# A change to a kernel

A Trainium2 kernel in Tile for eight cores. Each change is traced through the code before it is run; then its result is given, and at the end why.

## The inputs

From the reference program:

~~~python
kernel_name = 'mk_conv_seq_d2_conv_nchw192_r2_2932e1'
~~~

The reference program's inputs, by name, type and shape, before any split over the cores:

~~~text
x: bfloat16 [8, 96, 64, 64]
L0_conv_router_w: bfloat16 [4, 96]
L0_conv_router_b: bfloat16 [4]
L0_conv_fc1_w: bfloat16 [4, 192, 96]
L0_conv_fc1_b: bfloat16 [4, 192]
L0_conv_fc2_w: bfloat16 [4, 96, 192]
L0_conv_fc2_b: bfloat16 [4, 96]
L0_conv_scale: bfloat16 [1]
L1_conv_gamma: bfloat16 [96]
L1_conv_beta: bfloat16 [96]
L1_conv_W_in: bfloat16 [96, 384]
L1_conv_conv_w: bfloat16 [192, 4]
L1_conv_conv_b: bfloat16 [192]
L1_conv_W_xproj: bfloat16 [192, 38]
L1_conv_W_dt: bfloat16 [6, 192]
L1_conv_b_dt: bfloat16 [192]
L1_conv_A_log: bfloat16 [192, 16]
L1_conv_D: bfloat16 [192]
L1_conv_W_out: bfloat16 [192, 96]
~~~

## The kernel

This version passes the check below. Parts that the changes do not touch are left out, as marked.

~~~python
import concourse.bass as bass
import concourse.tile as tile
from concourse import mybir
from concourse.kernels.custom_comms.mesh import tile_mesh_allgather_device
BF = mybir.dt.bfloat16
F32 = mybir.dt.float32
ALU = mybir.AluOpType
AF = mybir.ActivationFunctionType
AX = mybir.AxisListType
L = 4096
C = 96
E = 4
HID = 192
DI = 192
NS = 16
T = 1024
NCH = L // T
def input_shard_spec():
    return {"x": (("core_a", "core_b", "hbm"), None, None, None)}
def kernel(tc, ins, outs):
    nc = tc.nc
    PS = bass.MemoryType.PSUM
    DR = bass.MemoryType.DRAM
    out = outs[0]
    from contextlib import ExitStack
    with ExitStack() as es:
        cst = es.enter_context(tc.tile_pool(name="cst", bufs=1))
# ... lines 28 to 39 stand in the diff
        nc.vector.memset(idf[:], 1.0)
        nc.gpsimd.affine_select(idf[:], idf[:], pattern=[[-1, 128]], compare_op=ALU.is_equal, fill=0.0, base=0, channel_multiplier=1)
        idb = cst.tile([128, 128], BF, name="idb")
        nc.vector.tensor_copy(idb[:], idf[:])
        xv = ins["x"][0].rearrange("c h w -> c (h w)")
        w1 = ins["L0_conv_fc1_w"]
        w2 = ins["L0_conv_fc2_w"]
        b1 = ins["L0_conv_fc1_b"]
        tmp = sc.tile([128, 4096], BF, name="ct", tag="ct", bufs=2)
        w1n = tmp[:, 0:576].rearrange("p (k c) -> p k c", c=C)
        w2n = tmp[0:96, 576:1344].rearrange("p (k c) -> p k c", c=128)
        b1n = cst.tile([128, 6], BF, name="b1n")
        b1v = b1[:, :].unsqueeze(2)
        for p in range(2):
            for (k, r0, r1, e, h0) in ((3 * p, 0, 128, 2 * p, 0), (3 * p + 1, 0, 64, 2 * p, 128), (3 * p + 1, 64, 128, 2 * p + 1, 128), (3 * p + 2, 0, 128, 2 * p + 1, 0)):
                n = r1 - r0
                nc.scalar.dma_start(w1n[r0:r1, k, :], w1[e, h0:h0 + n, :])
                nc.scalar.dma_start(w2n[:, k, r0:r1], w2[e, :, h0:h0 + n])
                nc.gpsimd.dma_start(b1n[r0:r1, k:k + 1], b1v[e, h0:h0 + n, :])
        w1T = cst.tile([96, 6, 128], BF, name="w1T")
        w2T = cst.tile([128, 8, C], BF, name="w2T")
        nc.vector.memset(w2T[:], 0.0)
        for k in range(6):
            q = pst()
            mm(q[0:96, 0:128], w1n[:, k, :], idb[:])
            nc.scalar.copy(w1T[:, k, :], q[0:96, 0:128])
        for e in range(4):
            kf = 3 * (e // 2) + (0 if e % 2 == 0 else 2)
            kh = 3 * (e // 2) + 1
            q = pst()
            mm(q[:, 0:96], w2n[:, kf, :], idb[0:96, 0:96])
            nc.vector.tensor_copy(w2T[:, 2 * e, :], q[:, 0:96])
            q = pst()
            mm(q[:, 0:96], w2n[:, kh, :], idb[0:96, 0:96])
            s = slice(0, 64) if e % 2 == 0 else slice(64, 128)
            nc.vector.tensor_copy(w2T[s, 2 * e + 1, :], q[s, 0:96])
        b1f = cst.tile([128, 6], F32, name="b1f")
        nc.vector.tensor_copy(b1f[:], b1n[:])
        rwn = cst.tile([4, C], BF, name="rwn")
        nc.gpsimd.dma_start(rwn[:], ins["L0_conv_router_w"][:, :])
        rwT = cst.tile([96, 4], BF, name="rwT")
        q = pst()
        mm(q[0:96, 0:4], rwn[:], idb[0:4, 0:4])
        nc.vector.tensor_copy(rwT[:], q[0:96, 0:4])
        rbb = cst.tile([128, 4], BF, name="rbb")
        nc.gpsimd.dma_start(rbb[:], ins["L0_conv_router_b"][:].partition_broadcast(128))
        scb = cst.tile([128, 1], BF, name="scb")
        nc.gpsimd.dma_start(scb[:], ins["L0_conv_scale"][:].partition_broadcast(128))
        scf = cst.tile([128, 1], F32, name="scf")
        nc.vector.tensor_copy(scf[:], scb[:])
        b2r = cst.tile([1, 4 * C], BF, name="b2r")
        nc.gpsimd.dma_start(b2r[:], ins["L0_conv_fc2_b"][:, :].rearrange("e c -> (e c)").unsqueeze(0))
        ones = cst.tile([1, 128], BF, name="ones")
        nc.vector.memset(ones[:], 1.0)
        win = cst.tile([96, 384], BF, name="win")
        nc.sync.dma_start(win[:], ins["L1_conv_W_in"][:, :])
        cwb = tmp[0:96, 1344:2112].rearrange("p (e k) -> p e k", k=4)
        nc.gpsimd.dma_start(tmp[0:96, 1344:2112], ins["L1_conv_conv_w"][:, :].rearrange("e k -> (e k)").partition_broadcast(96))
        wtF = cst.tile([96, 4, 128], BF, name="wtF")
        wtM = cst.tile([96, 4, 64], BF, name="wtM")
        for k in range(4):
            nc.vector.tensor_tensor(wtF[:, k, :], win[:, 0:128], cwb[:, 0:128, k], ALU.mult)
            nc.vector.tensor_tensor(wtM[:, k, :], win[:, 128:192], cwb[:, 128:192, k], ALU.mult)
        def col(name, src, bc_rows):
            t = cst.tile([128, 1], BF, name=name + "_b")
            for (p0, p1, s0) in bc_rows:
                nc.gpsimd.dma_start(t[p0:p1, :], src[s0:s0 + p1 - p0].unsqueeze(1))
# ... lines 107 to 109 left out
        FR = ((0, 128, 0),)
        MR = ((0, 64, 128), (64, 128, 128))
        cbF = col("cbF", ins["L1_conv_conv_b"], FR)
        cbM = col("cbM", ins["L1_conv_conv_b"], MR)
        bdF = col("bdF", ins["L1_conv_b_dt"], FR)
        bdM = col("bdM", ins["L1_conv_b_dt"], MR)
# ... lines 116 to 118 left out
        nc.gpsimd.dma_start(gmb[:, 0:1], ins["L1_conv_gamma"][:].unsqueeze(1))
        nc.gpsimd.dma_start(gmb[:, 1:2], ins["L1_conv_beta"][:].unsqueeze(1))
        gmf = cst.tile([96, 2], F32, name="gmf")
        nc.vector.tensor_copy(gmf[:], gmb[:])
        dgF = cst.tile([128, 128], BF, name="dgF")
        dgM = cst.tile([128, 128], BF, name="dgM")
        nc.vector.tensor_scalar(dgF[:], idf[:], dF[:], None, ALU.mult)
        nc.vector.tensor_scalar(dgM[:], idf[:], dM[:], None, ALU.mult)
        wx = ins["L1_conv_W_xproj"]
        wxF = cst.tile([128, 38], BF, name="wxF")
        nc.gpsimd.dma_start(wxF[:], wx[0:128, :])
        wxMf = cst.tile([128, 38], BF, name="wxMf")
        wxMr = cst.tile([128, 38], BF, name="wxMr")
        nc.vector.memset(wxMf[:], 0.0)
        nc.vector.memset(wxMr[:], 0.0)
        nc.gpsimd.dma_start(wxMf[0:64, :], wx[128:192, :])
        nc.gpsimd.dma_start(wxMr[64:128, :], wx[128:192, :])
        wdt = ins["L1_conv_W_dt"]
        wdF = cst.tile([6, 128], BF, name="wdF")
        nc.gpsimd.dma_start(wdF[:], wdt[:, 0:128])
        wdMf = cst.tile([6, 128], BF, name="wdMf")
        wdMr = cst.tile([6, 128], BF, name="wdMr")
        nc.vector.memset(wdMf[:], 0.0)
        nc.vector.memset(wdMr[:], 0.0)
        nc.gpsimd.dma_start(wdMf[:, 0:64], wdt[:, 128:192])
        nc.gpsimd.dma_start(wdMr[:, 64:128], wdt[:, 128:192])
        def negA(name, rows):
            t = cst.tile([128, NS], BF, name=name + "_b")
            for (p0, p1, s0) in rows:
                nc.gpsimd.dma_start(t[p0:p1, :], ins["L1_conv_A_log"][s0:s0 + p1 - p0, :])
            f = cst.tile([128, NS], F32, name=name)
            nc.scalar.activation(f[:], t[:], AF.Exp)
            nc.vector.tensor_scalar(f[:], f[:], -1.0, None, ALU.mult)
            return f
        AF_ = negA("AF", FR)
        AM_ = negA("AM", MR)
        dgA = {}
        for X, A_ in (("F", AF_), ("M", AM_)):
            t = cst.tile([128, NS, 128], BF, name="dgA" + X)
            for n in range(NS):
                nc.vector.tensor_scalar(t[:, n, :], idf[:], A_[:, n:n + 1], None, ALU.mult)
            dgA[X] = t
        dgA["R"] = dgA["F"]
        wo = ins["L1_conv_W_out"]
        woF = cst.tile([128, C], BF, name="woF")
        woM = cst.tile([64, C], BF, name="woM")
        nc.gpsimd.dma_start(woF[:], wo[0:128, :])
        nc.gpsimd.dma_start(woM[:], wo[128:192, :])
        nc.vector.tensor_scalar(woF[:], woF[:], 0.5, None, ALU.mult)
        nc.vector.tensor_scalar(woM[:], woM[:], 0.5, None, ALU.mult)
        xn = cst.tile([96, L + 6], BF, name="xn")
        nc.vector.memset(xn[:, 0:3], 0.0)
        nc.vector.memset(xn[:, L + 3:L + 6], 0.0)
        yA = cst.tile([128, L], BF, name="yA")
        yM = cst.tile([128, L], BF, name="yM")
        st = {X: cst.tile([128, NS], BF, name="st" + X) for X in "FMR"}
        x1d = dr.tile([128, L // 128, C], F32, name="x1d")
        zd0 = dr.tile([128, L], BF, name="zd0")
        zd1 = dr.tile([64, L], BF, name="zd1")
        scr = {d: dr.tile([NCH, NS, T], BF, name="scr" + d) for d in "fr"}
        dgd = {d: dr.tile([128, NS, 2, 4, 128], BF, name="dgd" + d) for d in "fr"}
        alls = dr.tile([8, 96, L], BF, name="alls")
        mined = dr.tile([96, L], BF, name="mined")
        zt = sc.tile([128, 2, 2, 4, 128], BF, name="dg", tag="dg", bufs=6)
        nc.vector.memset(zt[:], 0.0)
        for d in "fr":
# ... lines 185 to 295 stand in the diff
        def rv(i0, p, k):
            s = 3 + (L - 1 - i0 - p) + 3 - k
# ... lines 298 to 420 stand in the diff
            if t >= NG:
# ... lines 422 to 430 stand in the diff
            X, i, g = G[t]
            ct = sc.tile([128, 4, 2, 512], BF, name="ct", tag="ct", bufs=2)
# ... lines 433 to 474 stand in the diff
            X, i, g = G[t]
            uT, gT = RES[i]["uT" + X], B[t]["gT"]
            bp = psm.tile([128, 512], F32, name="bp", tag="bp")
            B[t]["bp", k] = bp
            for blk in range(4):
                bs = slice(blk * 128, blk * 128 + 128)
                for (p0, p1, d) in parts(X):
                    w = B[t]["dg", d, k // 2]
                    mm(bp[p0:p1, bs], gT[:, blk, k, p0:p1], w[:, k % 2, 0, blk, :], True, False)
                for (p0, p1, d) in parts(X):
                    w = B[t]["dg", d, k // 2]
                    mm(bp[p0:p1, bs], uT[:, 1, blk, p0:p1], w[:, k % 2, 1, blk, :], False, True)
        def scan(t, k):
# ... lines 488 to 501 stand in the diff
                    bs = slice(blk * 128, blk * 128 + 128)
                    for (p0, p1, d) in parts(X):
                        mm(yp[p0:p1, 0, bs], R["uT" + X][:, 0, blk, p0:p1], R["dc" + d][:, blk, :], False, False)
                if X != "M" and i >= 2:
                    for p in range(2):
                        if X == "F":
                            rhs = yA[:, i * T + p:i * T + p + 1023:2]
                        else:
                            s = L - 1 - i * T - p
# ... lines 511 to 532 stand in the diff
            X, i, g = G[t]
            b = B[t]
            if i < NCH - 1:
                nc.gpsimd.tensor_copy(st[X][:, 4 * g:4 * g + 4], b["h"][:, :, 512])
            hc = sc.tile([128, 4, 512], BF, name="hc", bufs=2)
# ... lines 538 to 549 stand in the diff
                h = sc.tile([128, 4, 514], BF, name="h", bufs=2)
                B[t]["h"] = h
                B[t]["kd"] = kd
                if i == 0:
                    nc.gpsimd.memset(h[:, :, 0:1], 0.0)
# ... lines 555 to 617 stand in the diff
~~~

## The check

Each version is built for the chip and then run in the instruction-level simulator with its race detector on. The run must end, and the outputs must be finite and agree with the reference within bounds. A version can fail by a data race, a semaphore race, a deadlock, NaN or inf, wrong values, a read of memory that it has not written, or a refusal by the build. The simulator fills memory that was never written with NaN and refuses most reads of bytes that still belong to an earlier tile. Tile gives a tile its slot at its first write; tiles of one tag take their slots in the order in which the code first writes them, while other ready work may be reordered; a deadlock over slots is found when the kernel is built.

## Change 1, to the kernel above

~~~diff
--- before.py
+++ after.py
@@ -28,12 +28,12 @@
         wk = es.enter_context(tc.tile_pool(name="wk", bufs=1))
         sc = es.enter_context(tc.tile_pool(name="sc", bufs=2))
         psm = es.enter_context(tc.tile_pool(name="psm", bufs=2, space=PS))
-        psy = es.enter_context(tc.tile_pool(name="psy", bufs=1, space=PS))
+        psy = es.enter_context(tc.tile_pool(name="psy", bufs=2, space=PS))
         dr = es.enter_context(tc.tile_pool(name="dr", bufs=1, space=DR))
         def mm(o, l, r, start=True, stop=True):
             nc.tensor.matmul(o, lhsT=l, rhs=r, start=start, stop=stop)
         def pst():
-            return psm.tile([128, 1024], F32, name="pt", tag="pt")
+            return psm.tile([128, 512], F32, name="pt", tag="pt")
         def lnexp():
             nc.scalar.preload_act_table_set("natural_log_exp_and_others")
         idf = cst.tile([128, 128], F32, name="idf")
@@ -185,111 +185,119 @@
             for g in range(8):
                 nc.sync.dma_start(dgd[d][:, 2 * g:2 * g + 2], zt[:])
         tt = nc.vector.tensor_tensor
-        def moe_pieces(c):
-            S = {}
-            def p0():
-                xs = wk.tile([96, T], BF, name="xs")
-                nc.sync.dma_start(xs[:], xv[:, c * T:(c + 1) * T])
-                S["xs"] = xs
-                lg = pst()
-                lgv = lg[:, 0:32].rearrange("p (j e) -> p j e", e=4)
-                for j in range(8):
-                    mm(lgv[:, j, :], xs[:, j * 128:j * 128 + 128], rwT[:])
-                l = wk.tile([128, 8, 4], F32, name="l")
-                tt(l[:], lgv, rbb[:].unsqueeze(1).broadcast_to([128, 8, 4]), ALU.add)
-                m = wk.tile([128, 6, 8], F32, name="m")
-                tt(m[:, 0], l[:, :, 0], l[:, :, 1], ALU.max)
-                tt(m[:, 1], l[:, :, 0], l[:, :, 1], ALU.min)
-                tt(m[:, 2], l[:, :, 2], l[:, :, 3], ALU.max)
-                tt(m[:, 3], l[:, :, 2], l[:, :, 3], ALU.min)
-                tt(m[:, 4], m[:, 0], m[:, 2], ALU.max)
-                tt(m[:, 5], m[:, 0], m[:, 2], ALU.min)
-                tt(m[:, 1], m[:, 1], m[:, 3], ALU.max)
-                tt(m[:, 5], m[:, 5], m[:, 1], ALU.max)
-                g = wk.tile([128, 8, 4], F32, name="g")
-                d = wk.tile([128, 8, 4], F32, name="d")
-                tt(m[:, 4], m[:, 4], m[:, 5], ALU.add)
-                nc.vector.scalar_tensor_tensor(d[:], m[:, 4].unsqueeze(2).broadcast_to([128, 8, 4]), -0.5, l[:], ALU.mult, ALU.add)
-                tt(g[:], l[:], m[:, 5].unsqueeze(2).broadcast_to([128, 8, 4]), ALU.is_ge)
-                nc.vector.tensor_scalar(g[:], g[:], scf[:], 0.5, ALU.mult, ALU.mult)
-                hid = wk.tile([128, 6, T], BF, name="hid", tag="hid")
-                S["hid"], S["g"] = hid, g
+        def gen_moe(c):
+            xs = wk.tile([96, T], BF, name="xs")
+            nc.sync.dma_start(xs[:], xv[:, c * T:(c + 1) * T])
+            yield
+            yield
+            lg = pst()
+            lgv = lg[:, 0:32].rearrange("p (j e) -> p j e", e=4)
+            for j in range(8):
+                mm(lgv[:, j, :], xs[:, j * 128:j * 128 + 128], rwT[:])
+            yield
+            l = wk.tile([128, 8, 4], F32, name="l")
+            tt(l[:], lgv, rbb[:].unsqueeze(1).broadcast_to([128, 8, 4]), ALU.add)
+            m = wk.tile([128, 6, 8], F32, name="m")
+            tt(m[:, 0], l[:, :, 0], l[:, :, 1], ALU.max)
+            tt(m[:, 1], l[:, :, 0], l[:, :, 1], ALU.min)
+            tt(m[:, 2], l[:, :, 2], l[:, :, 3], ALU.max)
+            tt(m[:, 3], l[:, :, 2], l[:, :, 3], ALU.min)
+            tt(m[:, 4], m[:, 0], m[:, 2], ALU.max)
+            tt(m[:, 5], m[:, 0], m[:, 2], ALU.min)
+            tt(m[:, 1], m[:, 1], m[:, 3], ALU.max)
+            tt(m[:, 5], m[:, 5], m[:, 1], ALU.max)
+            g = wk.tile([128, 8, 4], F32, name="g")
+            d = wk.tile([128, 8, 4], F32, name="d")
+            tt(m[:, 4], m[:, 4], m[:, 5], ALU.add)
+            nc.vector.scalar_tensor_tensor(d[:], m[:, 4].unsqueeze(2).broadcast_to([128, 8, 4]), -0.5, l[:], ALU.mult, ALU.add)
+            tt(g[:], l[:], m[:, 5].unsqueeze(2).broadcast_to([128, 8, 4]), ALU.is_ge)
+            nc.vector.tensor_scalar(g[:], g[:], scf[:], 0.5, ALU.mult, ALU.mult)
+            yield
+            hid = wk.tile([128, 6, T], BF, name="hid", tag="hid")
+            for hf in range(2):
+                hs = slice(hf * 512, hf * 512 + 512)
                 for k in range(6):
                     q = pst()
-                    for hf in range(2):
-                        mm(q[:, hf * 512:hf * 512 + 512], w1T[:, k, :], xs[:, hf * 512:hf * 512 + 512])
-                    nc.scalar.activation(hid[:, k, :], q[:], AF.Gelu, bias=b1f[:, k:k + 1])
-                nc.scalar.activation(d[:], d[:], AF.Tanh)
-                lnexp()
-                nc.vector.scalar_tensor_tensor(g[:], d[:], 1.0, g[:], ALU.add, ALU.mult)
-            def p1():
-                xs, hid, g = S["xs"], S["hid"], S["g"]
-                x1T = wk.tile([128, 8, C], F32, name="x1T")
-                mv = wk.tile([128, 8, 2], F32, name="mv")
-                st6 = wk.tile([128, 8, 6], F32, name="st6")
-                S["x1T"], S["mv"] = x1T, mv
-                for hf in range(2):
-                    ygs = []
-                    for jp in range(2):
-                        q = pst()
-                        for jh in range(2):
-                            j = hf * 4 + jp * 2 + jh
-                            b = jh * 512
-                            js = slice(j * 128, j * 128 + 128)
-                            mm(q[:, b:b + 384], ones[:], b2r[:], True, False)
-                            for e in range(4):
-                                kf = 3 * (e // 2) + (0 if e % 2 == 0 else 2)
-                                kh = 3 * (e // 2) + 1
-                                o = q[:, b + e * 96:b + e * 96 + 96]
-                                mm(o, hid[:, kf, js], w2T[:, 2 * e, :], False, False)
-                                mm(o, hid[:, kh, js], w2T[:, 2 * e + 1, :], False, e == 3)
-                        for jh in range(2):
-                            j = hf * 4 + jp * 2 + jh
-                            b = jh * 512
-                            yg = wk.tile([128, 4, C], BF, name="yg", bufs=4)
-                            tt(yg[:], q[:, b:b + 384].rearrange("p (e c) -> p e c", c=C), g[:, j, :].unsqueeze(2).broadcast_to([128, 4, C]), ALU.mult)
-                            ygs.append(yg)
-                    q = pst()
-                    for jj in range(4):
-                        j = hf * 4 + jj
-                        o = q[:, jj * 96:jj * 96 + 96]
-                        mm(o, xs[:, j * 128:j * 128 + 128], idb[0:96, 0:96], True, False)
-                        for e in range(4):
-                            mm(o, idb[:], ygs[jj][:, e, :], False, e == 3)
-                    nc.scalar.copy(x1T[:, hf * 4:hf * 4 + 4, :].rearrange("p j c -> p (j c)"), q[:, 0:384])
-                    for jj in range(4):
-                        j = hf * 4 + jj
-                        nc.vector.bn_stats(st6[:, j, :], q[:, jj * 96:jj * 96 + 96])
-                        nc.vector.bn_aggr(mv[:, j, :], st6[:, j, :])
-                nc.sync.dma_start(x1d[:, c * 8:c * 8 + 8, :], x1T[:])
-            def p2():
-                x1T, mv = S["x1T"], S["mv"]
-                rs = wk.tile([128, 8, 2], F32, name="rs")
-                nc.vector.tensor_scalar(rs[:, :, 0], mv[:, :, 1], 1e-5, None, ALU.add)
-                nc.scalar.activation(rs[:, :, 0], rs[:, :, 0], AF.Ln)
-                nc.scalar.activation(rs[:, :, 0], rs[:, :, 0], AF.Exp, scale=-0.5)
-                nc.vector.scalar_tensor_tensor(rs[:, :, 1], mv[:, :, 0], -1.0, rs[:, :, 0], ALU.mult, ALU.mult)
-                q = pst()
-                for j in range(8):
+                    mm(q[:], w1T[:, k, :], xs[:, hs])
+                    nc.scalar.activation(hid[:, k, hs], q[:], AF.Gelu, bias=b1f[:, k:k + 1])
+            nc.scalar.activation(d[:], d[:], AF.Tanh)
+            lnexp()
+            yield
+            nc.vector.scalar_tensor_tensor(g[:], d[:], 1.0, g[:], ALU.add, ALU.mult)
+            x1T = wk.tile([128, 8, C], F32, name="x1T")
+            mv = wk.tile([128, 8, 2], F32, name="mv")
+            st6 = wk.tile([128, 8, 6], F32, name="st6")
+            def w2mm(j):
+                js = slice(j * 128, j * 128 + 128)
+                q = pst()
+                mm(q[:, 0:384], ones[:], b2r[:], True, False)
+                for e in range(4):
+                    kf = 3 * (e // 2) + (0 if e % 2 == 0 else 2)
+                    kh = 3 * (e // 2) + 1
+                    o = q[:, e * 96:e * 96 + 96]
+                    mm(o, hid[:, kf, js], w2T[:, 2 * e, :], False, False)
+                    mm(o, hid[:, kh, js], w2T[:, 2 * e + 1, :], False, e == 3)
+                return q
+            def ygm(j, q):
+                yg = wk.tile([128, 4, C], BF, name="yg", bufs=3)
+                tt(yg[:], q[:, 0:384].rearrange("p (e c) -> p e c", c=C), g[:, j, :].unsqueeze(2).broadcast_to([128, 4, C]), ALU.mult)
+                return yg
+            def nsum(j0, ygs):
+                q = pst()
+                for jj in range(2):
+                    j = j0 + jj
+                    o = q[:, jj * 96:jj * 96 + 96]
+                    mm(o, xs[:, j * 128:j * 128 + 128], idb[0:96, 0:96], True, False)
+                    for e in range(4):
+                        mm(o, idb[:], ygs[jj][:, e, :], False, e == 3)
+                return q
+            def cons(j0, q):
+                nc.scalar.copy(x1T[:, j0:j0 + 2, :].rearrange("p j c -> p (j c)"), q[:, 0:192])
+                for jj in range(2):
+                    nc.vector.bn_stats(st6[:, j0 + jj, :], q[:, jj * 96:jj * 96 + 96])
+                    nc.vector.bn_aggr(mv[:, j0 + jj, :], st6[:, j0 + jj, :])
+            for j in range(0, 8, 2):
+                qa = w2mm(j)
+                yield
+                ya = ygm(j, qa)
+                qb = w2mm(j + 1)
+                yield
+                yb = ygm(j + 1, qb)
+                qn = nsum(j, (ya, yb))
+                yield
+                cons(j, qn)
+            nc.sync.dma_start(x1d[:, c * 8:c * 8 + 8, :], x1T[:])
+            rs = wk.tile([128, 8, 2], F32, name="rs")
+            nc.vector.tensor_scalar(rs[:, :, 0], mv[:, :, 1], 1e-5, None, ALU.add)
+            nc.scalar.activation(rs[:, :, 0], rs[:, :, 0], AF.Ln)
+            nc.scalar.activation(rs[:, :, 0], rs[:, :, 0], AF.Exp, scale=-0.5)
+            yield
+            nc.vector.scalar_tensor_tensor(rs[:, :, 1], mv[:, :, 0], -1.0, rs[:, :, 0], ALU.mult, ALU.mult)
+            for hf in range(2):
+                q = pst()
+                for jj in range(4):
+                    j = hf * 4 + jj
                     xh = wk.tile([128, C], BF, name="xh", bufs=4)
                     nc.vector.tensor_scalar(xh[:], x1T[:, j, :], rs[:, j, 0:1], rs[:, j, 1:2], ALU.mult, ALU.add)
-                    mm(q[0:96, j * 128:j * 128 + 128], xh[:], idb[:])
-                nc.vector.tensor_scalar(xn[:, 3 + c * T:3 + c * T + T], q[0:96, :], gmf[:, 0:1], gmf[:, 1:2], ALU.mult, ALU.add)
-            return [p0, p1, p2]
+                    mm(q[0:96, jj * 128:jj * 128 + 128], xh[:], idb[:])
+                yield
+                a = 3 + c * T + hf * 512
+                nc.scalar.activation(xn[:, a:a + 512], q[0:96, :], AF.Identity, bias=gmf[:, 1:2], scale=gmf[:, 0:1])
         def zproj(c):
             s0 = c * T
-            q = pst()
+            z = wk.tile([128, T], BF, name="zo0")
             for hf in range(2):
-                mm(q[:, hf * 512:hf * 512 + 512], win[:, 192:320], xn[:, 3 + s0 + hf * 512:3 + s0 + hf * 512 + 512])
-            z = wk.tile([128, T], BF, name="zo0")
+                q = pst()
+                mm(q[:], win[:, 192:320], xn[:, 3 + s0 + hf * 512:3 + s0 + hf * 512 + 512])
+                nc.scalar.activation(z[:, hf * 512:hf * 512 + 512], q[:], AF.Silu)
+            nc.sync.dma_start(zd0[:, s0:s0 + T], z[:])
+            q = pst()
+            for hf in range(2):
+                mm(q[hf * 64:hf * 64 + 64, :], win[:, 320:384], xn[:, 3 + s0 + hf * 512:3 + s0 + hf * 512 + 512])
+            z = wk.tile([128, 512], BF, name="zo1")
             nc.scalar.activation(z[:], q[:], AF.Silu)
-            nc.sync.dma_start(zd0[:, s0:s0 + T], z[:])
-            q = pst()
             for hf in range(2):
-                mm(q[0:64, hf * 512:hf * 512 + 512], win[:, 320:384], xn[:, 3 + s0 + hf * 512:3 + s0 + hf * 512 + 512])
-            z = wk.tile([64, T], BF, name="zo1")
-            nc.scalar.activation(z[:], q[0:64, :], AF.Silu)
-            nc.sync.dma_start(zd1[:, s0:s0 + T], z[:])
+                nc.sync.dma_start(zd1[:, s0 + hf * 512:s0 + hf * 512 + 512], z[hf * 64:hf * 64 + 64, :])
         def fw(i0, p, k):
             s = i0 + p + k
             return xn[:, s:s + 1023:2]
@@ -298,123 +306,157 @@
             e = s - 1023
             return xn[:, s:(e if e >= 0 else None):-2]
         PB = {"F": 1, "M": 1, "R": 2}
-        def prep_pieces(i, R, zch=()):
+        UN = {"F": ("F",), "M": ("M",), "R": ("R",)}
+        def xr_alloc(R, X):
+            if "xr" + X not in R:
+                R["xr" + X] = wk.tile([128, 2, 512], BF, name="xr" + X, bufs=PB[X])
+        def xr_piece(i, R, X):
             i0 = i * T
-            db = {}
-            def p0():
-                for X in "FRM":
-                    R["xr" + X] = wk.tile([128, 2, 512], BF, name="xr" + X, bufs=PB[X])
-                    q = pst()
-                    for p in range(2):
-                        ps = slice(p * 512, p * 512 + 512)
-                        for k in range(4):
-                            if X == "M":
-                                mm(q[0:64, ps], wtM[:, k, :], fw(i0, p, k), k == 0, k == 3)
-                                mm(q[64:128, ps], wtM[:, k, :], rv(i0, p, k), k == 0, k == 3)
-                            else:
-                                mm(q[:, ps], wtF[:, k, :], (fw if X == "F" else rv)(i0, p, k), k == 0, k == 3)
-                    nc.scalar.activation(R["xr" + X][:].rearrange("p a b -> p (a b)"), q[:], AF.Silu, bias=(cbM if X == "M" else cbF)[:])
-                for c in zch:
-                    zproj(c)
-                lnexp()
-            def p1():
-                for d, X, w in (("f", "F", wxMf), ("r", "R", wxMr)):
-                    xr, xm = R["xr" + X], R["xrM"]
-                    db[d] = wk.tile([38, 2, 512], BF, name="db" + d)
-                    q = pst()
-                    for p in range(2):
-                        ps = slice(p * 512, p * 512 + 512)
-                        mm(q[0:38, ps], wxF[:], xr[:, p, :], True, False)
-                        mm(q[0:38, ps], w[:], xm[:, p, :], False, True)
-                    nc.vector.tensor_copy(db[d][:].rearrange("p a b -> p (a b)"), q[0:38, :])
-                    nc.sync.dma_start(scr[d][i], db[d][22:38, :, :].rearrange("n p j -> n (p j)"))
-                    q = pst()
-                    for blk in range(4):
-                        bs = slice(blk * 128, blk * 128 + 128)
-                        mm(q[:, blk * 32:blk * 32 + 32], xr[:, 0, bs], wxF[:, 6:38], True, False)
-                        mm(q[:, blk * 32:blk * 32 + 32], xm[:, 0, bs], w[:, 6:38], False, True)
-                    bt = wk.tile([128, 4, 32], BF, name="bt")
-                    nc.vector.tensor_copy(bt[:].rearrange("p a b -> p (a b)"), q[:, 0:128])
-                    cb = wk.tile([128, 4, 16], F32, name="cb")
-                    tt(cb[:], bt[:, :, 0:16], bt[:, :, 16:32], ALU.mult)
-                    cs = wk.tile([128, 4], F32, name="cs")
-                    nc.vector.tensor_reduce(cs[:], cb[:], axis=AX.X, op=ALU.add)
-                    dc = wk.tile([128, 4, 128], BF, name="dc" + d, bufs=2 if d == "r" else 1)
-                    for blk in range(4):
-                        nc.vector.tensor_scalar(dc[:, blk, :], idb[:], cs[:, blk:blk + 1], None, ALU.mult)
-                    R["dc" + d] = dc
-            def scat(d):
-                for p in range(2):
-                    for blk in range(4):
-                        base = dgd[d][0, 0, p, blk, 0:1]
-                        dst = bass.AP(base.tensor, base.offset, [[1024, NS], [NS * 1024 + 1, 128]])
-                        nc.sync.dma_start(dst, db[d][6:22, p, blk * 128:blk * 128 + 128])
-            us = {}
-            def p2():
-                dts = {}
-                for X in "FMR":
-                    dt = wk.tile([128, 2, 512], F32, name="dt", bufs=1)
-                    dts[X] = dt
-                    q = pst()
-                    for p in range(2):
-                        ps = slice(p * 512, p * 512 + 512)
-                        if X == "M":
-                            mm(q[:, ps], wdMf[:], db["f"][0:6, p, :], True, False)
-                            mm(q[:, ps], wdMr[:], db["r"][0:6, p, :], False, True)
-                        else:
-                            mm(q[:, ps], wdF[:], db["f" if X == "F" else "r"][0:6, p, :])
-                    nc.scalar.activation(dt[:].rearrange("p a b -> p (a b)"), q[:], AF.Softplus, bias=(bdM if X == "M" else bdF)[:])
-                    R["dts" + X] = wk.tile([128, 512], F32, name="dts" + X, bufs=PB[X])
-                    R["dte" + X] = wk.tile([128, 512], BF, name="dte" + X, bufs=PB[X])
-                    R["dto" + X] = wk.tile([128, 512], BF, name="dto" + X, bufs=PB[X])
-                    u = wk.tile([128, 2, 512], BF, name="u", bufs=3)
-                    us[X] = u
-                    tt(u[:], dt[:], R["xr" + X][:], ALU.mult)
-                    nc.gpsimd.tensor_tensor(R["dts" + X][:], dt[:, 0, :], dt[:, 1, :], ALU.add)
-                    nc.gpsimd.tensor_copy(R["dto" + X][:], dt[:, 1, :])
-                    nc.gpsimd.tensor_copy(R["dte" + X][:], dt[:, 0, :])
-                lnexp()
-            def p3():
-                for X in "FMR":
-                    R["uT" + X] = wk.tile([128, 2, 4, 128], BF, name="uT" + X, bufs=PB[X])
-                    q = pst()
-                    for p in range(2):
-                        for blk in range(4):
-                            bs = slice(blk * 128, blk * 128 + 128)
-                            mm(q[:, p * 512 + blk * 128:p * 512 + blk * 128 + 128], us[X][:, p, bs], idb[:])
-                    nc.scalar.copy(R["uT" + X][:].rearrange("p a b c -> p (a b c)"), q[:])
-            return p0, p1, (lambda: scat("f")), p2, p3, (lambda: scat("r"))
-        def fin(c, hf):
+            for p in range(2):
+                q = pst()
+                for k in range(4):
+                    a, b = k == 0, k == 3
+                    if X == "F":
+                        mm(q[:], wtF[:, k, :], fw(i0, p, k), a, b)
+                    elif X == "R":
+                        mm(q[:], wtF[:, k, :], rv(i0, p, k), a, b)
+                    else:
+                        if X in ("M", "Mf"):
+                            mm(q[0:64, :], wtM[:, k, :], fw(i0, p, k), a, b)
+                        if X in ("M", "Mr"):
+                            mm(q[64:128, :], wtM[:, k, :], rv(i0, p, k), a, b)
+                r = {"Mf": slice(0, 64), "Mr": slice(64, 128)}.get(X, slice(0, 128))
+                nc.scalar.activation(R["xr" + X[0]][r, p, :], q[r, :], AF.Silu, bias=(cbM if X[0] == "M" else cbF)[r, :])
+        def db_piece(i, R, d):
+            X, w = ("F", wxMf) if d == "f" else ("R", wxMr)
+            hs = slice(0, 64) if d == "f" else slice(64, 128)
+            xr, xm = R["xr" + X], R["xrM"]
+            db = wk.tile([38, 2, 512], BF, name="db" + d)
+            R["db" + d] = db
+            for p in range(2):
+                q = pst()
+                mm(q[0:38, :], wxF[:], xr[:, p, :], True, False)
+                mm(q[0:38, :], w[hs, :], xm[hs, p, :], False, True)
+                yield
+                nc.scalar.copy(db[:, p, :], q[0:38, :])
+            nc.sync.dma_start(scr[d][i], db[22:38, :, :].rearrange("n p j -> n (p j)"))
+            q = pst()
+            for blk in range(4):
+                bs = slice(blk * 128, blk * 128 + 128)
+                mm(q[:, blk * 32:blk * 32 + 32], xr[:, 0, bs], wxF[:, 6:38], True, False)
+                mm(q[:, blk * 32:blk * 32 + 32], xm[hs, 0, bs], w[hs, 6:38], False, True)
+            yield
+            bt = wk.tile([128, 4, 32], BF, name="bt")
+            nc.vector.tensor_copy(bt[:].rearrange("p a b -> p (a b)"), q[:, 0:128])
+            cb = wk.tile([128, 4, 16], F32, name="cb")
+            tt(cb[:], bt[:, :, 0:16], bt[:, :, 16:32], ALU.mult)
+            cs = wk.tile([128, 4], F32, name="cs")
+            nc.vector.tensor_reduce(cs[:], cb[:], axis=AX.X, op=ALU.add)
+            dc = wk.tile([128, 4, 128], BF, name="dc" + d, bufs=2 if d == "r" else 1)
+            for blk in range(4):
+                nc.vector.tensor_scalar(dc[:, blk, :], idb[:], cs[:, blk:blk + 1], None, ALU.mult)
+            R["dc" + d] = dc
+        def scat(R, d):
+            for p in range(2):
+                for blk in range(4):
+                    base = dgd[d][0, 0, p, blk, 0:1]
+                    dst = bass.AP(base.tensor, base.offset, [[1024, NS], [NS * 1024 + 1, 128]])
+                    nc.sync.dma_start(dst, R["db" + d][6:22, p, blk * 128:blk * 128 + 128])
+        def sp_piece(R, X):
+            dt = wk.tile([128, 2, 512], BF, name="dt" + X, bufs=PB[X])
+            R["dt" + X] = dt
+            for p in range(2):
+                q = pst()
+                if X == "M":
+                    mm(q[:], wdMf[:], R["dbf"][0:6, p, :], True, False)
+                    mm(q[:], wdMr[:], R["dbr"][0:6, p, :], False, True)
+                else:
+                    mm(q[:], wdF[:], R["dbf" if X == "F" else "dbr"][0:6, p, :])
+                nc.scalar.activation(dt[:, p, :], q[:], AF.Softplus, bias=(bdM if X == "M" else bdF)[:])
+        def u_piece(R, X):
+            dt = R["dt" + X]
+            dts = wk.tile([128, 512], BF, name="dts" + X, bufs=PB[X])
+            R["dts" + X] = dts
+            u = wk.tile([128, 2, 512], BF, name="u", bufs=2)
+            tt(dts[:], dt[:, 0, :], dt[:, 1, :], ALU.add)
+            tt(u[:], dt[:], R["xr" + X][:], ALU.mult)
+            uT = wk.tile([128, 2, 4, 128], BF, name="uT" + X, bufs=PB[X])
+            R["uT" + X] = uT
+            yield
+            for p in range(2):
+                q = pst()
+                for blk in range(4):
+                    bs = slice(blk * 128, blk * 128 + 128)
+                    mm(q[:, bs], u[:, p, bs], idb[:])
+                yield
+                nc.scalar.copy(uT[:, p].rearrange("p b c -> p (b c)"), q[:])
+        def gen_prep(i, R, xs, ds, units, zch, t_db, t_uT, t_sc):
+            yield 12 * (i - 1) + 4
+            for X in xs:
+                xr_alloc(R, X[0])
+            for X in xs:
+                xr_piece(i, R, X)
+            for c in zch:
+                zproj(c)
+            lnexp()
+            yield
+            for d in ds:
+                yield from db_piece(i, R, d)
+            yield t_uT
+            for X in units:
+                sp_piece(R, X)
+            lnexp()
+            yield
+            if "f" in ds:
+                scat(R, "f")
+            for X in units:
+                yield from u_piece(R, X)
+            yield t_sc
+            if "r" in ds:
+                scat(R, "r")
+        def gen_fin(c, hf, bar):
             s0 = c * T + hf * 512
             s = slice(s0, s0 + 512)
             e = L - 1 - s0 - 512
             r = slice(L - 1 - s0, e if e >= 0 else None, -1)
+            yield bar
             fb = wk.tile([128, 6 * T], BF, name="hid", tag="hid")
             x1 = fb[:, 0:768].bitcast(F32).rearrange("p (j c) -> p j c", c=C)
             nc.sync.dma_start(x1, x1d[:, s0 // 128:s0 // 128 + 4, :])
-            z0 = fb[0:128, 1024:1536]
+            z0 = fb[:, 1024:1536]
             nc.sync.dma_start(z0, zd0[:, s])
             z1 = fb[0:64, 1536:2048]
             nc.sync.dma_start(z1, zd1[:, s])
-            g0 = fb[0:128, 2048:2560]
+            yield
+            yield
+            g0 = fb[:, 2048:2560]
             tt(g0, yA[:, s], z0, ALU.mult)
             q = pst()
-            mm(q[0:64, 0:512], idb[:, 0:64], yM[:, s], True, False)
-            mm(q[0:64, 0:512], idb[:, 64:128], yM[:, r], False, True)
+            mm(q[0:64, :], idb[:, 0:64], yM[:, s], True, False)
+            mm(q[0:64, :], idb[:, 64:128], yM[:, r], False, True)
+            yield
             g1 = fb[0:64, 2560:3072]
-            tt(g1, q[0:64, 0:512], z1, ALU.mult)
-            q = pst()
-            mm(q[0:96, 0:512], woF[:], g0, True, False)
-            mm(q[0:96, 0:512], woM[:], g1, False, False)
+            tt(g1, q[0:64, :], z1, ALU.mult)
+            yield
+            q = pst()
+            mm(q[0:96, :], woF[:], g0, True, False)
+            mm(q[0:96, :], woM[:], g1, False, False)
             for j in range(4):
                 mm(q[0:96, j * 128:j * 128 + 128], x1[:, j, :], idf[:], False, j == 3)
+            yield
             oc = fb[0:96, 3072:3584]
-            nc.scalar.copy(oc, q[0:96, 0:512])
+            nc.scalar.copy(oc, q[0:96, :])
             nc.sync.dma_start(mined[:, s], oc)
         RES = [dict() for _ in range(NCH)]
-        G = [(X, i, g) for i in range(NCH) for X in "FMR" for g in range(4)]
+        G = [(X, 0, g) for X in "FMR" for g in range(4)]
+        for i in range(1, NCH):
+            G += [(X, i, g) for g in range(4) for X in "FM"] + [("R", i, g) for g in range(4)]
         NG = len(G)
         B = [dict() for _ in range(NG)]
+        YP = {}
+        DG = {}
+        dgn = [0]
+        NDG = 6
         def parts(X):
             return ((0, 128, "f"),) if X == "F" else ((0, 128, "r"),) if X == "R" else ((0, 64, "f"), (64, 128, "r"))
         def ld_dg(t, hh):
@@ -422,9 +464,13 @@
                 return
             X, i, g = G[t]
             for (p0, p1, d) in parts(X):
-                w = sc.tile([128, 2, 2, 4, 128], BF, name="dg", tag="dg", bufs=6)
-                nc.sync.dma_start(w[:], dgd[d][:, 4 * g + 2 * hh:4 * g + 2 * hh + 2])
-                B[t]["dg", d, hh] = w
+                key = (d, i, g, hh)
+                if key not in DG or dgn[0] - DG[key][1] > 3:
+                    w = sc.tile([128, 2, 2, 4, 128], BF, name="dg", tag="dg", bufs=NDG)
+                    nc.sync.dma_start(w[:], dgd[d][:, 4 * g + 2 * hh:4 * g + 2 * hh + 2])
+                    DG[key] = (w, dgn[0])
+                    dgn[0] += 1
+                B[t]["dg", d, hh] = DG[key][0]
         def ld_ct(t):
             if t < 0 or t >= NG:
                 return
@@ -433,42 +479,39 @@
             for (p0, p1, d) in parts(X):
                 nc.sync.dma_start(ct[p0:p1].rearrange("p a b c -> p (a b c)"), scr[d][i, 4 * g:4 * g + 4, :].rearrange("n t -> (n t)").partition_broadcast(p1 - p0))
             B[t]["ct"] = ct
-        def psT(t):
+        def psT(t, blk):
             if t >= NG:
                 return
             X, i, g = G[t]
             R = RES[i]
-            gT = sc.tile([128, 4, 4, 128], BF, name="gT", bufs=2)
-            B[t]["gT"] = gT
-            for b2 in range(2):
-                q = pst()
-                for b in range(2):
-                    blk = 2 * b2 + b
-                    mm(q[:, b * 512:b * 512 + 512], R["dto" + X][:, blk * 128:blk * 128 + 128], dgA[X][:, 4 * g:4 * g + 4, :].rearrange("p a b -> p (a b)"))
-                nc.scalar.activation(gT[:, 2 * b2:2 * b2 + 2].rearrange("p a b c -> p (a b c)"), q[:], AF.Exp)
+            if blk == 0:
+                B[t]["gT"] = sc.tile([128, 4, 4, 128], BF, name="gT", bufs=2)
+            q = pst()
+            mm(q[:], R["dt" + X][:, 1, blk * 128:blk * 128 + 128], dgA[X][:, 4 * g:4 * g + 4, :].rearrange("p a b -> p (a b)"))
+            nc.scalar.activation(B[t]["gT"][:, blk].rearrange("p a b -> p (a b)"), q[:], AF.Exp)
         def M1(t):
             if t >= NG:
                 return
             X, i, g = G[t]
             gT = B[t]["gT"]
             tt(gT[:], gT[:], RES[i]["uT" + X][:, 0].unsqueeze(2).broadcast_to([128, 4, 4, 128]), ALU.mult)
-        def psA(t):
+        def psA(t, a):
             if t >= NG:
                 return
             X, i, g = G[t]
             R = RES[i]
-            ae = sc.tile([128, 4, 512], BF, name="ae", bufs=3)
-            B[t]["ae"] = ae
-            A_ = AM_ if X == "M" else AF_
-            for k2 in range(2):
-                for k in (2 * k2, 2 * k2 + 1):
-                    P = sc.tile([128, 512], F32, name="P", bufs=6)
-                    nc.scalar.activation(P[:], R["dts" + X][:], AF.Exp, scale=A_[:, 4 * g + k:4 * g + k + 1])
-                    B[t]["P", k] = P
-                q = pst()
-                for k in range(2):
-                    mm(q[:, k * 512:k * 512 + 512], dgA[X][:, 4 * g + 2 * k2 + k, :], R["dte" + X][:])
-                nc.scalar.activation(ae[:, 2 * k2:2 * k2 + 2].rearrange("p a b -> p (a b)"), q[:], AF.Exp)
+            if a == 0:
+                B[t]["ae"] = sc.tile([128, 4, 512], BF, name="ae", bufs=4)
+            k = a // 2
+            q = pst()
+            if a % 2 == 0:
+                P = sc.tile([128, 512], F32, name="P", bufs=6)
+                B[t]["P", k] = P
+                mm(q[:], dgA[X][:, 4 * g + k, :], R["dts" + X][:])
+                nc.scalar.activation(P[:], q[:], AF.Exp)
+            else:
+                mm(q[:], dgA[X][:, 4 * g + k, :], R["dt" + X][:, 0, :])
+                nc.scalar.activation(B[t]["ae"][:, k], q[:], AF.Exp)
         def bprime(t, k):
             if t >= NG:
                 return
@@ -488,14 +531,14 @@
             X, i, g = G[t]
             n = 4 * g + k
             nc.vector.tensor_tensor_scan(B[t]["h"][:, k, 1:513], B[t]["P", k][:], B[t]["bp", k][:], 0.0 if i == 0 else st[X][:, n:n + 1], ALU.mult, ALU.add)
-        def yflush(t):
+        def yflush(t, k):
             if t < 0:
                 return
             X, i, g = G[t]
             R = RES[i]
-            if g == 0:
+            if g == 0 and k == 0:
                 yp = psy.tile([128, 2, 512], F32, name="yp", tag="yp")
-                B[t]["yp"] = yp
+                YP[X] = yp
                 for p in range(2):
                     mm(yp[:, p, :], (dgM if X == "M" else dgF)[:], R["xr" + X][:, p, :], True, False)
                 for blk in range(4):
@@ -511,22 +554,20 @@
                             e = s - 1023
                             rhs = yA[:, s:(e if e >= 0 else None):-2]
                         mm(yp[:, p, :], idb[:], rhs, False, False)
-            else:
-                yp = B[t - 1]["yp"]
-                B[t]["yp"] = yp
-            for k in range(4):
-                last = g == 3 and k == 3
-                mm(yp[:, 0, :], idb[:], B[t]["ae"][:, k, :], False, last)
-                mm(yp[:, 1, :], idb[:], B[t]["hc"][:, k, :], False, last)
-            if g == 3:
+            yp = YP[X]
+            last = g == 3 and k == 3
+            mm(yp[:, 1, :], idb[:], B[t]["hc"][:, k, :], False, last)
+            mm(yp[:, 0, :], idb[:], B[t]["ae"][:, k, :], False, last)
+            if last:
                 if X == "M":
-                    nc.scalar.copy(yM[:, i * T:(i + 1) * T].rearrange("p (j t) -> p t j", t=2), yp[:])
+                    o = yM[:, i * T:(i + 1) * T]
                 elif X == "F":
-                    nc.scalar.copy(yA[:, i * T:(i + 1) * T].rearrange("p (j t) -> p t j", t=2), yp[:])
+                    o = yA[:, i * T:(i + 1) * T]
                 else:
                     s = L - 1 - i * T
                     e = s - T
-                    nc.scalar.copy(yA[:, s:(e if e >= 0 else None):-1].rearrange("p (j t) -> p t j", t=2), yp[:])
+                    o = yA[:, s:(e if e >= 0 else None):-1]
+                nc.scalar.copy(o.rearrange("p (j t) -> p t j", t=2), yp[:])
         def poolstuff(t):
             if t < 0 or t >= NG:
                 return
@@ -538,12 +579,32 @@
             b["hc"] = hc
             ke = b["kd"]
             nc.gpsimd.tensor_tensor(hc[:], b["h"][:, :, 1:513], b["ct"][:, :, 1, :], ALU.mult)
-            nc.gpsimd.tensor_tensor(b["ae"][:, 0:ke], b["ae"][:, 0:ke], b["ct"][:, 0:ke, 0, :], ALU.mult)
-        def step(t, fill, kd):
+            if ke:
+                nc.gpsimd.tensor_tensor(b["ae"][:, 0:ke], b["ae"][:, 0:ke], b["ct"][:, 0:ke, 0, :], ALU.mult)
+        Q = []
+        hold = [0]
+        def pull():
+            while Q:
+                try:
+                    return next(Q[0]), True
+                except StopIteration:
+                    Q.pop(0)
+            return None, False
+        def fl(t):
+            if hold[0] > t:
+                return False
+            v, ok = pull()
+            hold[0] = v or 0
+            return ok
+        def drain(g):
+            while g in Q:
+                pull()
+            hold[0] = 0
+        def step(t, kd):
+            f = lambda: fl(t)
+            ld_dg(t + 1, 0)
+            ld_dg(t + 1, 1)
             ld_ct(t)
-            ld_dg(t + 1, 0)
-            psT(t + 1)
-            yflush(t - 2)
             live = 0 <= t < NG
             if live:
                 X, i, g = G[t]
@@ -555,63 +616,78 @@
                 else:
                     nc.gpsimd.tensor_copy(h[:, :, 0], st[X][:, 4 * g:4 * g + 4])
             poolstuff(t - 1)
+            for b in range(4):
+                psT(t + 1, b)
             if live:
                 scan(t, 0)
+                f()
+                bprime(t, 2)
+            psA(t + 1, 0)
+            psA(t + 1, 1)
+            if live:
                 scan(t, 1)
-                bprime(t, 2)
+                f()
+                bprime(t, 3)
+            psA(t + 1, 2)
+            yflush(t - 2, 0)
+            psA(t + 1, 3)
+            yflush(t - 2, 1)
             M1(t + 1)
+            f()
             if live:
                 scan(t, 2)
-                bprime(t, 3)
-            psA(t + 1)
+            psA(t + 1, 4)
+            yflush(t - 2, 2)
+            psA(t + 1, 5)
+            yflush(t - 2, 3)
+            f()
             if live:
                 scan(t, 3)
+            psA(t + 1, 6)
+            psA(t + 1, 7)
+            bprime(t + 1, 0)
+            f()
+            if live:
                 ae = B[t]["ae"]
                 tt(ae[:], ae[:], h[:, :, 0:512], ALU.mult)
+                f()
                 if kd < 4:
                     tt(ae[:, kd:4], ae[:, kd:4], B[t]["ct"][:, kd:4, 0, :], ALU.mult)
-            ld_dg(t + 1, 1)
-            for f in fill:
-                f()
-            bprime(t + 1, 0)
             bprime(t + 1, 1)
-        FILL = {}
-        def at(t, *fs):
-            FILL.setdefault(t, []).extend(fs)
-        m1, m2 = moe_pieces(1), moe_pieces(2)
-        at(0, m1[0])
-        at(1, m1[1])
-        at(2, m1[2])
-        at(3, m2[0])
-        at(4, m2[1])
-        at(5, m2[2])
-        for i in range(1, NCH):
-            p0, p1, sf, p2, p3, sr = prep_pieces(i, RES[i], {1: (0, 3), 2: (1, 2), 3: ()}[i])
-            b0 = 12 * (i - 1)
-            at(b0 + 7, p0)
-            at(b0 + 8, p1, sf)
-            at(b0 + 9, p2)
-            at(b0 + 10, p3)
-            at(b0 + 11, sr)
-        at(34, lambda: fin(2, 0))
-        at(35, lambda: fin(2, 1))
-        at(38, lambda: fin(1, 0))
-        at(39, lambda: fin(1, 1))
-        at(46, lambda: fin(3, 0))
-        at(47, lambda: fin(3, 1))
         EN = mybir.EngineType
         with tc.manual_schedule(engines={EN.PE, EN.Activation, EN.DVE, EN.Pool}):
-            for c in (0, 3):
-                for f in moe_pieces(c):
-                    f()
-            p0, p1, sf, p2, p3, sr = prep_pieces(0, RES[0])
-            for f in (p0, p1, sf, sr, p2, p3):
-                f()
+            pro = gen_moe(0)
+            Q.append(pro)
+            drain(pro)
+            pro = gen_prep(0, RES[0], ("F", "Mf"), ("f",), ("F",), (), 0, 0, 0)
+            Q.append(pro)
+            drain(pro)
+            DL = {}
+            def add(g, dl=None):
+                Q.append(g)
+                if dl is not None:
+                    DL.setdefault(dl, []).append(g)
+            add(gen_moe(3))
+            add(gen_prep(0, RES[0], ("R", "Mr"), ("r",), ("M", "R"), (0, 3), 0, 0, 0), 3)
+            add(gen_moe(1))
+            add(gen_moe(2))
+            add(gen_prep(1, RES[1], ("F", "R", "M"), ("f", "r"), ("F", "M", "R"), (1, 2), 0, 8, 11), 11)
+            add(gen_prep(2, RES[2], ("F", "R", "M"), ("f", "r"), ("F", "M", "R"), (), 0, 20, 23), 23)
+            add(gen_prep(3, RES[3], ("F", "R", "M"), ("f", "r"), ("F", "M", "R"), (), 0, 32, 35), 35)
+            add(gen_fin(2, 0, 38))
+            add(gen_fin(2, 1, 38))
+            add(gen_fin(1, 0, 38))
+            add(gen_fin(1, 1, 38))
+            add(gen_fin(3, 0, 46))
+            add(gen_fin(3, 1, 46))
             for t in range(-1, NG + 2):
-                f = FILL.get(t, [])
-                step(t, f, 4 if f else 3)
-            fin(0, 0)
-            fin(0, 1)
+                for g in DL.get(t, []):
+                    drain(g)
+                step(t, 3)
+            for h in range(2):
+                add(gen_fin(0, h, 0))
+            while pull()[1]:
+                pass
         tile_mesh_allgather_device(tc, alls[:, :, :], mined[:, :], replica_groups=[list(range(8))])
         for r in range(8):
             nc.sync.dma_start(out[r].rearrange("c h w -> c (h w)"), alls[r])
~~~

### Trace

1. Hunks in order.
- Header: `psy` bufs 1→2, and `pst()` shrinks to `[128, 512]` F32 (one bank).
- MoE: `moe_pieces` becomes generator `gen_moe` using `xs`, `hid`, `yg` (bufs 3), `x1T` and `pt`. The `xn` write moves to the scalar engine.
- `zproj`: two halves, with the `zo1` halves stacked on partitions.
- Prep: `xr_piece`, `db_piece`, `sp_piece`, `u_piece` and `gen_prep`, with tags `xrF/M/R` (PB 1, 1, 2), `dt*`, `dts*` (now BF), `uT*` and `u` (bufs 2). `dte`/`dto` go.
- `fin` becomes `gen_fin`. `G` interleaves F and M for i≥1. `ld_dg` caches tiles in `DG`.
- `psT`, `psA` and `yflush` are split, `ae` bufs go 3→4, and `YP` is keyed by X.
- Scheduling: `FILL` is replaced by queue `Q`, `hold`, `pull`, `fl`, `drain` and deadlines `DL`.

2. PSUM. `pt` has 2 slots of one bank, `bp` 2 of one bank, `yp` 2 of two banks: 2+2+4 = 8 banks, all of PSUM. `YP[X]` has F and M open together in i≥1, and two `yp` slots cover that. Each open accumulation half is 512 fp32, a whole bank, so no `first_mm` clears a neighbour's bits.

3. SBUF. Per partition, `dt` goes from 4 KiB to 8, `dts` from 8 to 4, `dte`+`dto` 8 to 0, `ae` +4, `u` −2. The total shrinks.

4. Are partly written bytes read in the first half prep? `("F", "Mf")` writes `xrM` rows 0:64 only. `db_piece(..., "f")` reads `xm[hs, ...]` with `hs = slice(0, 64)`, and its stationary operand is `w[hs, :]`, so the unwritten rows are untouched. The second half prep reuses that tile through `if "xr" + X not in R` and fills 64:128. `fw(0, 1, 3)` reaches column 4+1022 = 1026, the last column of MoE chunk 0 (3..1026). Nothing unwritten is read.

5. `DG` reuse. For i≥1, F at group g loads two f tiles (counts n, n+1). M then finds them at distance 2 and loads r tiles between, so the distance stays within 3 of 6 slots. The reuse holds.

6. Slot timing of prep 1. `xrM` has one slot, and chunk 0's tile is last read by `yflush(4, 0)` in step 6. Can prep 1, held only to 4, write it too early? `gen_moe` has 2+1+1+1+12+1+2 = 20 yields, and a live step calls `f()` 6 times. moe(1) and moe(2) lie ahead in `Q`. After the drain at step 3 about 39 pulls remain, which fill steps 3 to 8 and reach into 9. Prep 1's body therefore starts at step 9, after step 6, so the lost margin does no harm there.

7. Deadline 3. `drain` of the second half of prep 0 runs before step 3, whose `psT(4, b)` and `ld_dg(4, ...)` need `dtM` and the scattered r blocks. On completion `pull` pops it and runs on into `gen_moe(1)`, which only loads `xs`. Harmless, but this shows how `pull` behaves: on `StopIteration` it does `Q.pop(0)` and loops to `next(Q[0])` of the following generator.

8. Deadline 11. Prep 1 cannot end before step 11, since its last hold is `yield t_sc` with 11, and `fl` returns False while `hold[0] > t`. At the start of step 11 `drain(prep1)` pulls until the generator leaves `Q`. The last pull resumes after `yield t_sc`, emits `scat(R, "r")`, hits `StopIteration`, pops, and calls `next` on `gen_prep(2, ...)`. That generator yields `12 * (i - 1) + 4` = 16. `drain` discards the value and then executes `hold[0] = 0`. The gate of 16 is gone.

9. The first `f()` in step 11 comes after `scan(11, 0)`. `hold[0]` is 0, so `pull` resumes `gen_prep(2)` past its first yield: `xr_alloc`, then `xr_piece(2, R, "F")`. Its scalar activation is the first write of chunk 2's `xrF`, a tag with one slot (`PB["F"]` = 1).

10. Who still holds that slot? Chunk 1's `xrF` is read by `mm(yp[:, p, :], ..., R["xr" + X][:, p, :], True, False)` in `yflush(t, 0)` at g = 0. For i = 1 that is t = 12, `(F, 1, 0)`, and `yflush(t - 2, 0)` reaches it in step 14. `xrM` likewise is read at t = 13, in step 15. The gate of 16 was the one thing that placed the new writes after both reads.

11. Can the scalar engine be passed, or the tensor engine reach step 14 first? All four compute engines are inside `tc.manual_schedule`, so these instructions stand in code order, and the Trainium skill gives the scalar queue as strict FIFO. The activation writing chunk 2's `xrF` waits for release of chunk 1's tile, that is, for tensor-engine matmuls of step 14. The tensor engine first meets the rest of `xr_piece`: F at p = 0 and p = 1 takes the two `pt` slots, and R at p = 0 needs one that the blocked activation must free. The `psA(12, ...)` matmuls stand behind it too. MATMULs run in program order by the skill's tensor page, so step 14 is never reached. Each engine waits on the other.

12. Remaining places. The same loss of hold recurs at deadlines 23 and 35; at 35 `gen_fin(2, 0, 38)` loses its 38. These lie later. The `xn` activation with `[96, 1]` F32 scale and bias pointers and the `xm[64:128]` matmul operands on matching start partitions are legal forms.

13. Forecast: the slot cycle on `xrF` at step 11 follows from printed lines on every schedule, and no earlier fault was found. Since tile slots are resolved when the kernel is built, the build is expected to report a deadlock.

Verdict before the run: it deadlocks (chance of passing: 6 in 100).

### Result

The version deadlocked.

~~~text
concourse.bass_interp.DeadlockException: Deadlock detected!
Tile hid_6890 (needed by I-6891, InstDMACopy from kernel.py::425) is waiting for a slot of tag 'hid' (without tag= or offset=, a tile's tag is its name) of pool 'wk' (bufs=1); all of that tag's slots are held by hid_6525.
Tile xrF_3283 (needed by I-3291, InstActivation from kernel.py::329) is waiting for a slot of tag 'xrF' (without tag= or offset=, a tile's tag is its name) of pool 'wk' (bufs=1); all of that tag's slots are held by xrF_2905.
Tile pt_3298 (needed by I-3299, InstMatmult from kernel.py::34) is waiting for a slot of tag 'pt' (without tag= or offset=, a tile's tag is its name) of pool 'psm' (bufs=2); all of that tag's slots are held by pt_3286, pt_3292.
Tile dg_3593 (needed by I-3594, InstDMACopy from kernel.py::470) is waiting for a slot of tag 'dg' (without tag= or offset=, a tile's tag is its name) of pool 'sc' (bufs=6); all of that tag's slots are held by dg_3000, dg_3257, dg_3259, dg_3448, dg_3450, dg_3591.
Tile ct_3595 (needed by I-3596, InstDMACopy from kernel.py::480) is waiting for a slot of tag 'ct' (without tag= or offset=, a tile's tag is its name) of pool 'sc' (bufs=2); all of that tag's slots are held by ct_3261, ct_3452.
If the tiles on a line above must be live at the same time, raise bufs= for their tag or give some of them another tag.
Core 0, ins I-3297, InstActivation from kernel.py::329 deadlocked waiting for instruction I-3291, InstActivation from kernel.py::329 to start in instruction I-3297
Core 0, ins I-3300, InstMatmult from kernel.py::34 deadlocked waiting for instruction I-3299, InstMatmult from kernel.py::34 to start in instruction I-3300
Core 0, ins I-3301, InstMatmult from kernel.py::34 deadlocked waiting for instruction I-3300, InstMatmult from kernel.py::34 to start in instruction I-3301
Core 0, ins I-3303, InstActivation from kernel.py::329 deadlocked waiting for instruction I-3302, InstMatmult from kernel.py::34 to complete in instruction I-3303
[cut]
~~~

## Trying a fix

Steps 8 to 11 hold: `xrF_3283` at I-3291 waits for `xrF_2905`, and `pt_3298` finds `pt_3286` and `pt_3292` unreleased. A repair can keep the successor's hold that `pull` returns; doing so in `drain` also mends deadlines 23 and 35. The message is cut.

~~~diff
--- before.py
+++ after.py
@@ -599,6 +599,5 @@
         def drain(g):
             while g in Q:
-                pull()
-            hold[0] = 0
+                hold[0] = pull()[0] or 0
         def step(t, kd):
             f = lambda: fl(t)
~~~

The drain at step 11 leaves 16 in `hold[0]`, so chunk 2's `xrF` and `xrM` writes follow their readers in steps 14 and 15. The later drains keep 28 and 38 likewise. No memory is added. By count, four `ae`, two `hc`, two `bp` and six `dg` slots suffice. What remains is a second fault hidden by the first, chiefly the bf16 `dts` now behind `P`, whose rounding may press the bounds. Chance of passing: 80 in 100.

The patched version passed the check.

The pass confirms that the build's deadlock is gone and that the bf16 `dts` behind `P` stays within bounds; the patched version was not run on a chip. The patch cures the fault: `drain` keeps the successor's first hold. It gives up only starts ahead of those holds. Prep 1's gate of 4 could be mended too: its body clears the `xrM` read of step 6 by pull count alone.

## Why change 1 failed

Rule, from the code: where engines keep a fixed order, a tile must not be first written at a point where the last read of the tile whose slot it needs stands, on its own engine, behind work that waits for that write. With one slot, as for `xrF`, that is the tile written just before. Before the change, `at(b0 + 7, p0)` tied each prep to a fixed step, 19 for chunk 2, and no hold could be lost.

On a chip. The build stops while the instructions are being ordered, so no program exists and nothing reaches a chip.

The trace in hindsight. The forecast of a deadlock was right. Steps 8 to 11 decided it, and they hold. Step 6's count also holds: 39 pulls at 6 per step put the body of prep 1 late in step 9.

Step 12's second instance is real in code: deadline 35 strips the 38 from `gen_fin(2, 0, 38)`. The message does not show it: its `hid` line is likely a later fin waiting behind an earlier one, which the stop at step 11 would leave waiting with or without the 38. The patched version keeps the hold there and at deadline 23 through the same line of `drain`. No deciding step rested on left-out lines.

To carry over. When work is fed from a queue of generators whose yields are hold times, run the exhaustion of one generator by hand: see whether the next one is started in the same call, and whether its first hold is kept or overwritten. Then check each tag whose slots the hold was protecting against the step in which the old tile is last read.
